# A change to a kernel

A Trainium2 kernel in raw Bass for eight cores. Each change is traced through the code before it is run; then its result is given, and at the end why.

## The inputs

From the reference program:

~~~python
kernel_name = 'mk_seq_preln_d1_jaxref_1024_73b811'
def setup_inputs(seed: int = 0):
    np.random.seed(seed)
    _w = jnp.asarray
    def _L0_attn_setup():
        import jax, jax.numpy as jnp
        import numpy as np
        B, S, D = (2, 2048, 1024)
        H, DH = (16, 64)
        WINDOW = 128
        key = jax.random.key(seed)
        k1, k2, k3 = jax.random.split(key, 3)
        x = jax.random.normal(k1, (B, S, D), dtype=jnp.float32)
        w_qkv = jax.random.normal(k2, (D, 3 * D), dtype=jnp.float32) * (1.0 / np.sqrt(D))
        w_out = jax.random.normal(k3, (D, D), dtype=jnp.float32) * (1.0 / np.sqrt(D))
        return {'x': x, 'w_qkv': w_qkv, 'w_out': w_out}
    _L0_attn_in = _L0_attn_setup()
    def _L0_ffn_setup():
        import jax, jax.numpy as jnp
        import numpy as np
        QB = 127.0
        EPS = 1e-05
        def _ste(x, q):
            return x + jax.lax.stop_gradient(q - x)
        def bitlinear(x, W, b):
            w_scale = jnp.clip(jnp.mean(jnp.abs(W)), EPS, None)
            Wq = _ste(W, jnp.clip(jnp.round(W / w_scale), -1.0, 1.0) * w_scale)
            x_scale = jnp.clip(jnp.max(jnp.abs(x), axis=-1, keepdims=True), EPS, None)
            xq = _ste(x, jnp.clip(jnp.round(x * (QB / x_scale)), -QB - 1.0, QB) * (x_scale / QB))
            return jnp.einsum('bnd,hd->bnh', xq, Wq) + b
        key = jax.random.key(seed)
        k0, k1, k2 = jax.random.split(key, 3)
        B, N, D = (8, 4096, 1024)
        H = int(D * 4.0)
        x = jax.random.normal(k0, (B, N, D), dtype=jnp.float32)
        W1 = jax.random.normal(k1, (H, D), dtype=jnp.float32) * 0.02
        b1 = jnp.zeros((H,), dtype=jnp.float32)
        W2 = jax.random.normal(k2, (D, H), dtype=jnp.float32) * 0.02
        b2 = jnp.zeros((D,), dtype=jnp.float32)
        return {'x': x, 'W1': W1, 'b1': b1, 'W2': W2, 'b2': b2}
    _L0_ffn_in = _L0_ffn_setup()
    _d = {
        "L0_attn_x": _L0_attn_in["x"],
        "L0_attn_w_qkv": _L0_attn_in["w_qkv"],
        "L0_attn_w_out": _L0_attn_in["w_out"],
        "L0_ffn_W1": _L0_ffn_in["W1"],
        "L0_ffn_b1": _L0_ffn_in["b1"],
        "L0_ffn_W2": _L0_ffn_in["W2"],
        "L0_ffn_b2": _L0_ffn_in["b2"],
    }
    _x0 = _d["L0_attn_x"]
    _d["L0_attn_x"] = jax.random.normal(jax.random.fold_in(jax.random.key(seed), 1), (16, 2048, 1024), dtype=_x0.dtype)
    del _x0
    return _d
~~~

## The kernel

This version passes the check below. Parts that the changes do not touch are left out, as marked.

~~~python
import numpy as np
import ml_dtypes
from contextlib import ExitStack
import concourse.bass as bass
import concourse.mybir as mybir
from concourse.bass_utils import run_bass_kernel_spmd
F32 = mybir.dt.float32
# ... lines 8 to 13 stand in the diff
B, S, D = 16, 2048, 1024
NCORES = 8
SEQ_PC = B // NCORES
T = 128
TPS = S // T
DC = D // 128
HN, DH = 16, 64
HF = 4096
NEG = -1.0e9
RND = 1536.0
BIG = 3.0e38
_SB_BASE = 16640
_SB_TOP = 229376
# ... lines 27 to 32 left out
def _build(nt):
    ntok = nt * T
    nstep = 4 * nt
    nc = bass.Bass("TRN2", target_bir_lowering=False)
    x_d = nc.dram_tensor("xc", [ntok, D], F32, kind="ExternalInput").ap()
    wqkv_d = nc.dram_tensor("wqkv", [D, 3 * D], F32, kind="ExternalInput").ap()
    wout_d = nc.dram_tensor("wout", [D, D], F32, kind="ExternalInput").ap()
    w1_d = nc.dram_tensor("w1t", [D, HF], F32, kind="ExternalInput").ap()
    w2_d = nc.dram_tensor("w2t", [HF, D], F32, kind="ExternalInput").ap()
# ... lines 42 to 48 stand in the diff
    cur = [_SB_BASE]
    def sb(name, n, dt, at=None):
        o = cur[0] if at is None else at
        o = (o + 31) & ~31
        h = nc._state.alloc_sbuf_tensor_at(name, [128, n], dt, offset=o)
        if at is None:
# ... lines 55 to 64 stand in the diff
    rstd2 = sb("rstd2", nt, F32)
    rsum = sb("rsum", 2 * nt, F32)
    cells = [sb("cells0", 48, F32), sb("cells1", 48, F32)]
    lnc = [sb("lnc0", 18, F32), sb("lnc1", 18, F32)]
    fqc = [sb("fqc0", 8, F32), sb("fqc1", 8, F32)]
    fhc = [sb("fhc0", 8, F32), sb("fhc1", 8, F32)]
    absc = sb("absc", 64, F32)
    W0 = (cur[0] + 63) & ~63
    cur[0] = W0
# ... lines 74 to 80 left out
    A2 = cur[0]
    xr = [sb("xr%d" % i, D, F32) for i in range(5)]
    xln = sb("xln", D, BF16)
    xlnT = [sb("xlnT%d" % i, D, BF16) for i in range(2)]
# ... lines 85 to 87 left out
    msc = [sb("msc%d" % i, D, F32) for i in range(2)]
    probs = [sb("probs%d" % i, D, BF16) for i in range(2)]
    PT = [sb("PT%d" % i, D, BF16) for i in range(2)]
# ... lines 91 to 97 stand in the diff
    assert cur[0] <= _SB_TOP, cur[0]
# ... lines 99 to 119 stand in the diff
            return ctx.enter_context(nc.psum_tensor(name, [128, n], dt)).ap()
        sc = [ps("sc0", 512, F32), ps("sc1", 512, F32)]
# ... lines 122 to 128 stand in the diff
            s = _Sem(name)
            s.h = ctx.enter_context(nc.semaphore(name))
            SEMS.append(s)
            return s
# ... lines 133 to 142 stand in the diff
        d_xt = sem("dT")
        d_tq = [sem("dQ%d" % i) for i in range(4)]
        QUEUE = {"pe": [], "dve": [], "act": [], "pool": [], "sp": []}
        def op(q, fn, waits=(), sig=True):
            s = ESEM[q] if sig else None
            QUEUE[q].append(([w for w in waits if w is not None], fn, s, 1))
            if s is None:
                return None
            s.n += 1
            return (s, s.n)
        def dma(q, out, in_, s, waits=()):
            QUEUE[q].append((
                [w for w in waits if w is not None],
                lambda e: e.dma_start(out=out, in_=in_), s, 16))
            s.n += 16
            return (s, s.n)
        def dma_tr(out, in_, s, waits=()):
            o = out.rearrange("p (c k) -> p c k", c=8)
            QUEUE["sp"].append((
                [w for w in waits if w is not None],
                lambda e: e.dma_start_transpose(out=o, in_=in_), s, 16))
            s.n += 16
            return (s, s.n)
        def mm(out, lhsT, rhs, start, stop, waits=(), sig=False):
            return op("pe", lambda e: e.matmul(out=out, lhsT=lhsT, rhs=rhs,
                                               start=start, stop=stop),
                      waits, sig)
        def tr(out, in_, ident, waits=(), sig=False):
            return op("pe", lambda e: e.transpose(out=out, in_=in_,
                                                  identity=ident), waits, sig)
        def act(out, in_, func, waits=(), bias=None, scale=None, accum=None):
# ... lines 174 to 182 left out
        def ts(q, out, in0, s1, s2, op0, op1=None, waits=()):
            if op1 is None:
                return op(q, lambda e: e.tensor_scalar(
                    out=out, in0=in0, scalar1=s1, scalar2=None, op0=op0), waits)
            return op(q, lambda e: e.tensor_scalar(
                out=out, in0=in0, scalar1=s1, scalar2=s2, op0=op0, op1=op1),
                waits)
        def tt(q, out, in0, in1, o, waits=()):
            return op(q, lambda e: e.tensor_tensor(out=out, in0=in0, in1=in1,
                                                   op=o), waits)
        def stt(out, in0, s, in1, op0, op1, waits=(), accum=None):
# ... lines 194 to 197 left out
            return op("dve", lambda e: e.scalar_tensor_tensor(
                out=out, in0=in0, scalar=s, in1=in1, op0=op0, op1=op1,
                accum_out=accum), waits)
        def red(out, in_, o, waits=(), absv=False):
            return op("dve", lambda e: e.tensor_reduce(
                out=out, in_=in_, axis=AX.X, op=o, apply_absolute_value=absv),
                waits)
        def recip(out, in_, waits=()):
            return op("dve", lambda e: e.reciprocal(out=out, in_=in_), waits)
        def vcopy(out, in_, waits=()):
            return op("dve", lambda e: e.tensor_copy(out=out, in_=in_), waits)
        def memset(q, ap_, val):
            return op(q, lambda e: e.memset(ap_, val))
        tk = {}
        def tok(*key):
            return tk.get(key if len(key) > 1 else key[0])
        tfree = [None, None]
        tturn = [0]
        def tbank():
            i = tturn[0]
            tturn[0] = 1 - i
# ... lines 219 to 225 stand in the diff
            s = t % 5
            tk["x", t] = dma("sp", xr[s], x_d[t * T:(t + 1) * T, :], d_x[s],
                             [tok("spill", t - 5), tok("sq", t - 5)])
        load_x(0)
        dma("sp", identb, identb_d, d_const)
# ... lines 231 to 241 left out
        npc = len(pieces)
        piece_ld = {}
        def piece_load(i):
            src, dst, key = pieces[i]
            piece_ld[i] = dma("sp", wst[i % 16], src, d_wst[i % 16],
                              [tok("cast", i - 16)])
        def piece_cast(i):
            src, dst, key = pieces[i]
# ... lines 250 to 253 left out
            else:
                v = act(dst, wst[i % 16], AF.Copy, w)
                tk[key + ("a",)] = v
            tk["cast", i] = v
        for i in range(16):
            piece_load(i)
# ... lines 260 to 274 stand in the diff
            for h in range(2):
# ... lines 276 to 310 stand in the diff
            w = [tok("xlnT", t), ffree[half], tok("w", g, "v"),
                 tok("w", g, "a")]
            for pr in range(4):
                col = g * D + (half * 4 + pr) * 128
                for c in range(DC):
# ... lines 316 to 321 left out
        def qk_ev(t, g, half):
            if g == 0:
                dst = qT[t % 2][:, half * 512:(half + 1) * 512]
            else:
                o = (t % 3) * D + half * 512
                dst = kT[:, o:o + 512]
# ... lines 328 to 331 left out
        def v_pe(t, half):
# ... lines 333 to 341 left out
        def v_ev(t, half):
            ffree[half] = act(vh[t % 3][:, half * 512:(half + 1) * 512],
                              fb[half], AF.Copy,
                              [tok("V", t, half), tok("AV", 4 * (t - 2) + 3)])
            tk["vh", t, half] = ffree[half]
# ... lines 347 to 354 left out
        def s_pe(j):
# ... lines 356 to 359 left out
            for pp in range(2):
                pr = 2 * c + pp
                for o in range(2):
                    p = mm(sc[o][:, pp * 256:pp * 256 + n],
# ... lines 364 to 366 left out
                           sig=(pp == 1 and o == 1))
# ... lines 368 to 394 left out
        def ex(j, hh):
# ... lines 396 to 399 left out
            v = act(probs[j % 2][:, hh * 256:hh * 256 + n],
                    msc[j % 2][:, hh * 256:hh * 256 + n], AF.Exp,
                    [tok("ttr", j, hh), tok("T", j - 2), tok("rcp", t - 2, 1)],
                    bias=cl[:, col:col + 1], scale=-1.0,
                    accum=cl[:, 16 + col:17 + col])
            if hh == 3:
                tk["EXP", j] = v
        def t_pe(j):
# ... lines 408 to 414 stand in the diff
                    i = hh * 2 + k
                    p = tr(tb[b][:, i * 128:(i + 1) * 128],
                           probs[j % 2][:, i * 128:(i + 1) * 128], identb, w,
                           sig=(hh == 3 and k == nb - 1))
# ... lines 419 to 432 stand in the diff
                blocks = [t]
            elif t % 3 == 0:
# ... lines 435 to 440 left out
            for hh in range(4):
                h = 4 * c + hh
                for k, bt in enumerate(blocks):
                    i = hh * 2 + k
                    p = mm(av[:, h * 64:(h + 1) * 64],
# ... lines 446 to 448 left out
                           sig=(hh == 3 and k == len(blocks) - 1))
                    w = ()
            tk["AV", j] = p
        def norm(t, half):
# ... lines 453 to 457 left out
            r = cl[:, 32 + 8 * half:40 + 8 * half]
            tk["N", t, half] = tt(
                "dve",
                attn[:, half * 512:(half + 1) * 512].rearrange(
                    "p (h d) -> p h d", h=8),
# ... lines 463 to 483 stand in the diff
            for c in range(DC):
                o = c * D + half * 512
                p = mm(dst, attnT[:, c * 128:(c + 1) * 128], wout[:, o:o + 512],
                       c == 0, c == DC - 1, w if c == 0 else (),
                       sig=(c == DC - 1))
            tk["O", t, half] = p
        def resid(t, half, src):
            x = xr[t % 5][:, half * 512:(half + 1) * 512]
            v = stt(x, src, 1.0, x, ALU.mult, ALU.add,
                    [tok("O", t, half), tok("xln", t)],
                    accum=rsum[:, 2 * t + half:2 * t + half + 1])
            tk["R", t, half] = v
            return v
        def ln2_sum(t):
            a = tt("dve", rsum[:, 2 * t:2 * t + 1], rsum[:, 2 * t:2 * t + 1],
                   rsum[:, 2 * t + 1:2 * t + 2], ALU.add,
                   [tok("R", t, 0), tok("R", t, 1)])
            tk["nmean", t] = ts("dve", nmean[:, t:t + 1],
                                rsum[:, 2 * t:2 * t + 1], -1.0 / D, None,
                                ALU.mult, waits=[a])
        def ln2_sq(t):
            tk["sq", t] = act(junk, xr[t % 5], AF.Square,
                              [tok("R", t, 0), tok("R", t, 1),
                               tok("nmean", t)],
                              bias=nmean[:, t:t + 1],
                              accum=ssq[:, t:t + 1])
        def spill(t):
            tk["spill", t] = dma("pool", x1_d[t * T:(t + 1) * T, :], xr[t % 5],
                                 d_sp[t % 5],
                                 [tok("R", t, 0), tok("R", t, 1)])
        def ln2_rstd(t0, t1):
            a = act(rstd2[:, t0:t1], ssq[:, t0:t1], AF.Ln,
                    [tok("sq", t1 - 1), tok("konst")], scale=1.0 / D,
                    bias=c_eps)
            a = act(rstd2[:, t0:t1], rstd2[:, t0:t1], AF.Exp, [a], scale=-0.5)
            for t in range(t0, t1):
                tk["rstd2", t] = a
        tasks = [("a1", i) for i in range(32)]
# ... lines 522 to 524 left out
        tasks += [("q2", i) for i in range(32)]
        ntask = len(tasks)
        task_ld = {}
        def task_src(kind, i):
            if kind in ("a1", "q1"):
# ... lines 530 to 544 stand in the diff
            a = ts("dve", wsc[:, o:o + 1], tbf[b][:, 0:1], 1.0 / (HF * D), 1e-5,
                   ALU.mult, ALU.max, [p])
            tfree[b] = a
            ts("dve", wsc[:, o + 1:o + 2], wsc[:, o:o + 1], 0.5, None,
               ALU.mult, waits=[a])
            ts("dve", wsc[:, o + 2:o + 3], wsc[:, o:o + 1], -0.5, None,
# ... lines 551 to 564 stand in the diff
                    o = (i // 4) * HF + (i % 4) * D
# ... lines 566 to 594 stand in the diff
                    [tok("xc", t), tok("hb", t - 2, 7)], absv=True)
            a = ts("dve", c[:, 1:2], c[:, 0:1], rstd2[:, t:t + 1], 1e-5,
                   ALU.mult, ALU.max, [a, tok("rstd2", t)])
            r = recip(c[:, 2:3], c[:, 1:2], [a])
            r = ts("dve", c[:, 3:4], c[:, 2:3], rstd2[:, t:t + 1], 127.0,
                   ALU.mult, ALU.mult, [r])
# ... lines 601 to 633 stand in the diff
                fhc[t % 2][:, r:r + 1], hbuf[:, r * 1024:(r + 1) * 1024],
                ALU.max, [tok("gelu", t, 2 * r + 1), tok("out", t - 2)],
                absv=True)
        def fh(t):
            c = fhc[t % 2]
            a = red(c[:, 4:5], c[:, 0:4], ALU.max, [tok("hmax", t, 3)])
            a = ts("dve", c[:, 4:5], c[:, 4:5], 1e-5, None, ALU.max, waits=[a])
            r = recip(c[:, 5:6], c[:, 4:5], [a])
            tk["fh", t] = ts("dve", c[:, 6:7], c[:, 5:6], 127.0, None,
                             ALU.mult, waits=[r])
            tk["s2", t] = ts("dve", c[:, 7:8], c[:, 4:5], wsc[:, 8:9], None,
                             ALU.mult, waits=[a, tok("thr", 1)])
        def rnd(t, r):
# ... lines 647 to 653 stand in the diff
                                hq[:, r * 1024:(r + 1) * 1024], -RND, None,
                                ALU.add, waits=[tok("rnd", t, r)])
        def tq(t, r):
            tk["hqT", t, r] = dma_tr(hqT[:, r * 1024:(r + 1) * 1024],
                                     hqb[:, r * 1024:(r + 1) * 1024], d_tq[r],
                                     [tok("hq", t, r), tok("W2", t - 1)])
        def w2_pe(t, k0, k1):
            p = None
            for k in range(k0, k1):
# ... lines 663 to 667 left out
                for n in range(2):
                    p = mm(av[:, n * 512:(n + 1) * 512],
                           hqT[:, k * 128:(k + 1) * 128],
                           W2q[:, k * D + n * 512:k * D + (n + 1) * 512],
                           k == 0, k == 31, w, sig=(k == 31 and n == 1))
                    w = ()
            if k1 == 32:
                tk["W2", t] = p
        def out(t):
# ... lines 677 to 866 stand in the diff
            def body(eng):
                seen = {}
# ... lines 869 to 879 left out
        with nc.Block() as block:
# ... lines 881 to 884 left out
            block.sync(run("sp"))
    mybir.codegen_inst_isa_subclasses(nc)
# ... lines 887 to 899 stand in the diff
    x = np.ascontiguousarray(np.asarray(L0_attn_x, dtype=np.float32))
    wqkv = np.ascontiguousarray(np.asarray(L0_attn_w_qkv, dtype=np.float32))
    wout = np.ascontiguousarray(np.asarray(L0_attn_w_out, dtype=np.float32))
    w1t = np.ascontiguousarray(np.asarray(L0_ffn_W1, dtype=np.float32).T)
# ... lines 904 to 910 stand in the diff
    nc = _NC_CACHE[nt]
    in_maps = []
    for c in range(NCORES):
        xs = np.ascontiguousarray(
# ... lines 915 to 921 stand in the diff
    return np.concatenate(
        [r["y"].reshape(SEQ_PC, S, D) for r in res.results], axis=0)
~~~

## The check

Each version is built for the chip and then run in the instruction-level simulator with its race detector on. The run must end, and the outputs must be finite and agree with the reference within bounds. A version can fail by a data race, a semaphore race, a deadlock, NaN or inf, wrong values, a read of memory that it has not written, or a refusal by the build. The simulator fills memory that was never written with NaN and refuses most reads of bytes that still belong to an earlier tile.

## Change 1, to the kernel above

~~~diff
--- before.py
+++ after.py
@@ -8,6 +8,7 @@
 BF16 = mybir.dt.bfloat16
 F16 = mybir.dt.float16
 F8 = mybir.dt.float8e4
+U8 = mybir.dt.uint8
 AF = mybir.ActivationFunctionType
 ALU = mybir.AluOpType
 AX = mybir.AxisListType
@@ -42,7 +43,6 @@
     b1_d = nc.dram_tensor("b1", [HF], F32, kind="ExternalInput").ap()
     b2_d = nc.dram_tensor("b2", [D], F32, kind="ExternalInput").ap()
     identb_d = nc.dram_tensor("identb", [128, 128], BF16, kind="ExternalInput").ap()
-    identh_d = nc.dram_tensor("identh", [128, 128], F16, kind="ExternalInput").ap()
     masks_d = nc.dram_tensor("masks", [128, 384], F32, kind="ExternalInput").ap()
     y_d = nc.dram_tensor("y", [ntok, D], F32, kind="ExternalOutput").ap()
     x1_d = nc.dram_tensor("x1sp", [ntok, D], F32, kind="Internal").ap()
@@ -55,10 +55,9 @@
             cur[0] = o + n * mybir.dt.size(dt)
         return h.ap()
     identb = sb("identb", 128, BF16)
-    identh = sb("identh", 128, F16)
     masks = sb("masks", 384, F32)
     konst = sb("konst", 8, F32)
-    c_eps, c_rnd, c_nrnd = konst[:, 0:1], konst[:, 1:2], konst[:, 2:3]
+    c_eps, c_rnd = konst[:, 0:1], konst[:, 1:2]
     wsc = sb("wsc", 12, F32)
     nmean = sb("nmean", nt, F32)
     ssq = sb("ssq", nt, F32)
@@ -91,7 +90,9 @@
     attn = sb("attn", D, BF16)
     attnT = sb("attnT", D, BF16)
     stg = [sb("stg%d" % i, D, F32) for i in range(2)]
-    tern = sb("tern", D, BF16)
+    stg += [sb("stg%d" % i, D, F32, at=W0 + 48 * 1024 + (i - 2) * 4096)
+            for i in range(2, 6)]
+    tern = [sb("tern%d" % i, D, U8) for i in range(2)]
     junk = sb("junk", D, BF16)
     ones = sb("ones", 128, F32, at=cur[0])
     cur[0] += 512
@@ -99,21 +100,19 @@
     cur[0] = A0
     b1b = sb("b1b", HF, F32)
     b2b = sb("b2b", D, F32)
-    x1r = [sb("x1r%d" % i, D, F32) for i in range(4)]
-    xcb = [sb("xcb%d" % i, D, F32) for i in range(2)]
-    xq = sb("xq", D, F16)
-    xqT = sb("xqT", D, BF16)
+    hbuf = sb("hbuf", HF, F32)
+    hb = [sb("hb%d" % i, 512, F32) for i in range(4)]
     assert cur[0] <= A1, cur[0]
     cur[0] = A1
-    hbuf = sb("hbuf", HF, F32)
-    assert cur[0] <= A2
-    cur[0] = A2
-    hb = [sb("hb%d" % i, 512, F32) for i in range(4)]
     hq = sb("hq", HF, F16)
     hqT = sb("hqT", HF, BF16)
-    yb = [sb("yb%d" % i, D, F32) for i in range(2)]
-    assert cur[0] <= _SB_TOP
-    xqb = xq.bitcast(BF16)
+    assert cur[0] <= A2
+    x1r = [xr[2], xr[3], xr[4], xr[0]]
+    xcb = stg[0:2]
+    xq = xln.bitcast(F16)
+    xqT = xlnT[0]
+    yb = msc
+    xqb = xln
     hqb = hq.bitcast(BF16)
     with ExitStack() as ctx:
         def ps(name, n, dt):
@@ -122,7 +121,6 @@
         av = ps("av", 1024, F32)
         fb = [ps("f0", 512, F32), ps("f1", 512, F32)]
         tb = [ps("tA", 1024, BF16), ps("tB", 1024, BF16)]
-        tbh = [tb[0].bitcast(F16), tb[1].bitcast(F16)]
         tbf = [tb[0].bitcast(F32), tb[1].bitcast(F32)]
         SEMS = []
         def sem(name):
@@ -133,10 +131,12 @@
         ESEM = {"pe": sem("sP"), "dve": sem("sV"), "act": sem("sA"),
                 "pool": sem("sG")}
         d_const = sem("dC")
-        d_bias = sem("dB")
+        d_bias = [sem("dB%d" % i) for i in range(5)]
+        d_xlnT = [sem("dU%d" % i) for i in range(2)]
+        d_at = sem("dA")
         d_wst = [sem("dW%d" % i) for i in range(16)]
         d_x = [sem("dX%d" % i) for i in range(5)]
-        d_stg = [sem("dS%d" % i) for i in range(2)]
+        d_stg = [sem("dS%d" % i) for i in range(6)]
         d_sp = [sem("dP%d" % i) for i in range(5)]
         d_x1 = [sem("dL%d" % i) for i in range(4)]
         d_y = [sem("dY%d" % i) for i in range(2)]
@@ -219,7 +219,6 @@
             return i
         k1 = memset("pool", c_eps, 1e-5)
         k1 = memset("pool", c_rnd, RND)
-        k1 = memset("pool", c_nrnd, -RND)
         tk["konst"] = k1
         tk["ones"] = memset("pool", ones, 1.0)
         def load_x(t):
@@ -260,15 +259,13 @@
             if i == 1:
                 load_x(1)
             if i == 3:
-                dma("sp", identh, identh_d, d_const, [tk["cb"]])
-                tk["ch"] = (d_const, d_const.n)
-                dma("sp", masks, masks_d, d_const, [tk["ch"]])
+                dma("sp", masks, masks_d, d_const, [tk["cb"]])
                 tk["cm"] = (d_const, d_const.n)
             if i == 7:
                 load_x(2)
             if i == 11:
                 load_x(3)
-        def ln1(t):
+        def ln1_stats(t):
             x = xr[t % 5]
             c = lnc[t % 2]
             a = None
@@ -276,35 +273,28 @@
                 a = op("dve", lambda e, o=c[:, 6 * h:6 * h + 6],
                        i=x[:, h * 512:(h + 1) * 512]: e.bn_stats(out=o, in_=i),
                        [tok("x", t), tok("xln", t - 2), tok("ln", t - 2)])
-            a = op("dve", lambda e: e.bn_aggr(out=c[:, 12:14], in_=c[:, 0:12]),
-                   [a])
-            b = act(c[:, 14:15], c[:, 13:14], AF.Ln, [a, tok("konst")],
-                    bias=c_eps)
-            b = act(c[:, 15:16], c[:, 14:15], AF.Exp, [b], scale=-0.5)
-            tk["ln", t] = b
-            v = op("dve", lambda e: e.scalar_tensor_tensor(
+            tk["mv", t] = op("dve", lambda e: e.bn_aggr(
+                out=c[:, 12:14], in_=c[:, 0:12]), [a])
+        def ln1_rstd(t):
+            c = lnc[t % 2]
+            b = act(c[:, 14:15], c[:, 13:14], AF.Ln,
+                    [tok("mv", t), tok("konst")], bias=c_eps)
+            tk["ln", t] = act(c[:, 15:16], c[:, 14:15], AF.Exp, [b],
+                              scale=-0.5)
+        def ln1_nmr(t):
+            c = lnc[t % 2]
+            tk["nmr", t] = op("dve", lambda e: e.scalar_tensor_tensor(
                 out=c[:, 16:17], in0=c[:, 12:13], scalar=-1.0,
-                in1=c[:, 15:16], op0=ALU.mult, op1=ALU.mult), [b])
-            tk["nmr", t] = v
+                in1=c[:, 15:16], op0=ALU.mult, op1=ALU.mult), [tok("ln", t)])
         def xln_(t):
             c = lnc[t % 2]
             tk["xln", t] = ts("pool", xln, xr[t % 5], c[:, 15:16], c[:, 16:17],
                               ALU.mult, ALU.add,
                               [tok("nmr", t), tok("ln", t), tok("x", t),
-                               tok("X", t - 1)])
-        def x_pe(t):
-            b = tbank()
-            for c in range(DC):
-                p = tr(tb[b][:, c * 128:(c + 1) * 128],
-                       xln[:, c * 128:(c + 1) * 128], identb,
-                       [tok("xln", t), tfree[b], tok("cb")] if c == 0 else (),
-                       sig=(c == DC - 1))
-            tk["X", t] = p
-            tk["xb", t] = b
-        def x_ev(t):
-            b = tk["xb", t]
-            tk["xlnT", t] = tfree[b] = act(
-                xlnT[t % 2], tb[b], AF.Copy, [tok("X", t), tok("V", t - 2, 1)])
+                               tok("xlnT", t - 1)])
+        def x_tr(t):
+            tk["xlnT", t] = dma_tr(xlnT[t % 2], xln, d_xlnT[t % 2],
+                                   [tok("xln", t), tok("V", t - 2, 1)])
         ffree = [None, None]
         def qk_pe(t, g, half):
             p = None
@@ -408,7 +398,7 @@
             t = j // 4
             nb = 1 if t % TPS == 0 else 2
             b = tbank()
-            w = [tok("EXP", j), tfree[b]]
+            w = [tok("EXP", j), tfree[b], tok("cb")]
             p = None
             for hh in range(4):
                 for k in range(nb):
@@ -419,14 +409,16 @@
                     w = ()
             tk["T", j] = p
             tk["tbk", j] = b
-        def pt_ev(j):
+        def pt_ev(j, on_act=False):
             b = tk["tbk", j]
             if (j // 4) % TPS == 0:
                 o = PT[j % 2].rearrange("p (h n) -> p h n", h=4)[:, :, 0:128]
                 i = tb[b].rearrange("p (h n) -> p h n", h=4)[:, :, 0:128]
             else:
                 o, i = PT[j % 2], tb[b]
-            tk["PT", j] = tfree[b] = vcopy(o, i, [tok("T", j), tok("AV", j - 2)])
+            w = [tok("T", j), tok("AV", j - 2)]
+            tk["PT", j] = tfree[b] = (act(o, i, AF.Copy, w) if on_act
+                                      else vcopy(o, i, w))
         def av_pe(j):
             t, c = j // 4, j % 4
             if t % TPS == 0:
@@ -463,21 +455,11 @@
                 av[:, half * 512:(half + 1) * 512].rearrange(
                     "p (h d) -> p h d", h=8),
                 r.unsqueeze(2).to_broadcast([128, 8, 64]), ALU.mult,
-                [a, tok("AV", 4 * t + 2 * half + 1), tok("AT", t - 1)])
-        def at_pe(t):
-            b = tbank()
-            p = None
-            for c in range(DC):
-                p = tr(tb[b][:, c * 128:(c + 1) * 128],
-                       attn[:, c * 128:(c + 1) * 128], identb,
-                       [tok("N", t, 0), tok("N", t, 1), tfree[b]]
-                       if c == 0 else (), sig=(c == DC - 1))
-            tk["AT", t] = p
-            tk["ab", t] = b
-        def at_ev(t):
-            b = tk["ab", t]
-            tk["attnT", t] = tfree[b] = act(
-                attnT, tb[b], AF.Copy, [tok("AT", t), tok("O", t - 1, 1)])
+                [a, tok("AV", 4 * t + 2 * half + 1), tok("attnT", t - 1)])
+        def at_tr(t):
+            tk["attnT", t] = dma_tr(attnT, attn, d_at,
+                                    [tok("N", t, 0), tok("N", t, 1),
+                                     tok("O", t - 1, 1)])
         def o_pe(t, half, dst, free):
             w = [tok("attnT", t), free, tok("w", 3, "v"), tok("w", 3, "a")]
             p = None
@@ -530,15 +512,23 @@
                 return w1_d[(i // 4) * 128:(i // 4 + 1) * 128,
                             (i % 4) * D:(i % 4 + 1) * D]
             return w2_d[i * 128:(i + 1) * 128, :]
+        def slot(n):
+            return n % 6 if n < 96 else n % 2
+        last_user = {}
+        prior = {}
+        for n in range(ntask):
+            prior[n] = last_user.get(slot(n))
+            last_user[slot(n)] = n
         def task_load(n):
-            if n < ntask:
-                kind, i = tasks[n]
-                task_ld[n] = dma("sp", stg[n % 2], task_src(kind, i),
-                                 d_stg[n % 2], [tok("task", n - 2)])
+            kind, i = tasks[n]
+            k = slot(n)
+            task_ld[n] = dma("sp", stg[k], task_src(kind, i), d_stg[k],
+                             [tok("task", prior[n]), tok("w", 3, "a"),
+                              tok("w", 3, "v")])
         def scale_pe(g):
             b = tbank()
             v = red(wsc[:, 10 + g:11 + g], absc[:, 32 * g:32 * g + 32],
-                    ALU.add, [tok("abs", g)])
+                    ALU.add, [tok("absa", g), tok("absv", g)])
             p = mm(tbf[b][:, 0:1], ones, wsc[:, 10 + g:11 + g], True, True,
                    [v, tfree[b], tok("ones")], sig=True)
             o = 5 * g
@@ -551,14 +541,25 @@
                ALU.mult, waits=[a])
             tk["thr", g] = ts("dve", wsc[:, o + 3:o + 4], wsc[:, o:o + 1],
                               1.0 / 127.0, None, ALU.mult, waits=[a])
+        def task_pool(n):
+            kind, i = tasks[n]
+            g = 0 if kind[1] == "1" else 1
+            tk["tern", n] = ts("pool", tern[n % 2], stg[slot(n)],
+                               wsc[:, 5 * g + 2:5 * g + 3], None, ALU.is_lt,
+                               waits=[task_ld[n], tok("thr", g),
+                                      tok("ternq", n % 2)])
         def task_run(n):
             kind, i = tasks[n]
-            s = stg[n % 2]
+            s = stg[slot(n)]
             g = 0 if kind[1] == "1" else 1
             if kind[0] == "a":
-                v = act(s, s, AF.Abs, [task_ld[n]],
-                        accum=absc[:, 32 * g + i:32 * g + i + 1])
-                tk["abs", g] = v
+                a = absc[:, 32 * g + i:32 * g + i + 1]
+                if n < 32 and n % 2 == 0:
+                    v = red(a, s, ALU.add, [task_ld[n]], absv=True)
+                    tk["absv", g] = v
+                else:
+                    v = act(s, s, AF.Abs, [task_ld[n]], accum=a)
+                    tk["absa", g] = v
                 tk["task", n] = v
             else:
                 if g == 0:
@@ -566,29 +567,36 @@
                     dst = W1q[:, o:o + D]
                 else:
                     dst = W2q[:, i * D:(i + 1) * D]
-                a = ts("dve", tern, s, wsc[:, 5 * g + 2:5 * g + 3], None,
-                       ALU.is_lt, waits=[task_ld[n], tok("thr", g),
-                                         tok("tern")])
                 v = op("dve", lambda e, th=wsc[:, 5 * g + 1:5 * g + 2]:
                        e.scalar_tensor_tensor(
-                           out=dst, in0=s, scalar=th, in1=tern, op0=ALU.is_gt,
-                           op1=ALU.subtract, saturate=False),
-                       [a, tok("w", 3, "a"), tok("w", 3, "v")])
-                tk["tern"] = v
+                           out=dst, in0=s, scalar=th, in1=tern[n % 2],
+                           op0=ALU.is_gt, op1=ALU.subtract, saturate=False),
+                       [tok("tern", n), tok("w", 3, "a"), tok("w", 3, "v")]
+                       + [tok("task", k) for k in range(90, 96) if g == 1])
+                tk["ternq", n % 2] = v
                 tk["task", n] = v
                 tk["wq", g] = v
-            task_load(n + 2)
         def load_x1(t, waits=()):
             s = t % 4
             tk["x1", t] = dma("sp", x1r[s], x1_d[t * T:(t + 1) * T, :], d_x1[s],
                               [tok("spill", t), tok("out", t - 4)] + list(waits))
-        def front_pool(t):
+        def load_bias(i):
+            if i < 4:
+                tk["b1", i] = dma("sp", b1b[:, i * D:(i + 1) * D],
+                                  b1_d[i * D:(i + 1) * D].partition_broadcast(
+                                      128), d_bias[i], [tok("V", nt - 1, 1)])
+            else:
+                tk["b2"] = dma("sp", b2b, b2_d.partition_broadcast(128),
+                               d_bias[4], [tok("V", nt - 1, 1)])
+        def front_pool(t, waits=()):
+            tk["xc", t] = ts("pool", xcb[t % 2], x1r[t % 4], nmean[:, t:t + 1],
+                             None, ALU.add,
+                             waits=[tok("x1", t), tok("nmean", t),
+                                    tok("xq", t - 2)] + list(waits))
+        def add_bias(t):
             x = x1r[t % 4]
-            a = ts("pool", xcb[t % 2], x, nmean[:, t:t + 1], None, ALU.add,
-                   waits=[tok("x1", t), tok("nmean", t), tok("xq", t - 2)])
-            tk["xc", t] = a
             tk["xbias", t] = tt("pool", x, x, b2b, ALU.add,
-                                [tok("bias"), a])
+                                [tok("b2"), tok("xc", t)])
         def front_dve(t):
             c = fqc[t % 2]
             a = red(c[:, 0:1], xcb[t % 2], ALU.max,
@@ -601,33 +609,40 @@
             tk["dq", t] = ts("dve", c[:, 4:5], c[:, 1:2], wsc[:, 3:4], None,
                              ALU.mult, waits=[a, tok("thr", 0)])
             a = ts("dve", xq, xcb[t % 2], c[:, 3:4], RND,
-                   ALU.mult, ALU.add, [r, tok("xqT", t - 1)])
+                   ALU.mult, ALU.add,
+                   [r, tok("xqT", t - 1) if t else tok("xlnT", nt - 1)])
             tk["xq", t] = ts("dve", xqb, xq, -RND, None, ALU.add, waits=[a])
         def xt(t):
             tk["xqT", t] = dma_tr(xqT, xqb, d_xt,
-                                  [tok("xq", t), tok("W1", t - 1, 7)])
+                                  [tok("xq", t), tok("W1", t - 1, 7),
+                                   tok("V", nt - 2, 1)])
         ub = [sc[0], sc[1], fb[0], fb[1]]
         ufree = [None] * 4
+        def ubank(t, u):
+            return (2, 3, 2, 3, 2, 3, 0, 1)[u] if t == 0 else u % 4
         def w1_pe(t, u):
-            w = [tok("xqT", t), ufree[u % 4], tok("wq", 0)]
+            b = ubank(t, u)
+            w = [tok("xqT", t), ufree[b], tok("wq", 0)]
             p = None
             for c in range(DC):
                 o = c * HF + u * 512
-                p = mm(ub[u % 4], xqT[:, c * 128:(c + 1) * 128],
+                p = mm(ub[b], xqT[:, c * 128:(c + 1) * 128],
                        W1q[:, o:o + 512], c == 0, c == DC - 1,
                        w if c == 0 else (), sig=(c == DC - 1))
             tk["W1", t, u] = p
         def pre_gelu(t, u):
             c = fqc[t % 2]
-            tk["hb", t, u] = ufree[u % 4] = stt(
-                hb[u % 4], ub[u % 4], c[:, 4:5], b1b[:, u * 512:(u + 1) * 512],
+            b = ubank(t, u)
+            tk["hb", t, u] = ufree[b] = stt(
+                hb[u % 4], ub[b], c[:, 4:5], b1b[:, u * 512:(u + 1) * 512],
                 ALU.mult, ALU.add,
-                [tok("W1", t, u), tok("dq", t), tok("bias"),
+                [tok("W1", t, u), tok("dq", t), tok("b1", u // 2),
+                 tok("V", nt - 1, 1),
                  tok("gelu", t, u - 4) if u >= 4 else tok("gelu", t - 1, u + 4)])
         def gelu(t, u):
             tk["gelu", t, u] = act(
                 hbuf[:, u * 512:(u + 1) * 512], hb[u % 4], AF.Gelu,
-                [tok("hb", t, u), tok("hmax", t - 1, u // 2),
+                [tok("hb", t, u), tok("V", nt - 1, 1), tok("hmax", t - 1, u // 2),
                  tok("rnd", t - 1, u // 2)])
         def hmax(t, r):
             tk["hmax", t, r] = red(
@@ -647,7 +662,7 @@
             tk["rnd", t, r] = act(
                 hq[:, r * 1024:(r + 1) * 1024],
                 hbuf[:, r * 1024:(r + 1) * 1024], AF.Identity,
-                [tok("fh", t), tok("hqT", t - 1, r)],
+                [tok("fh", t), tok("hqT", t - 1, r), tok("O", nt - 1, 1)],
                 bias=c_rnd, scale=fhc[t % 2][:, 6:7])
         def unoff(t, r):
             tk["hq", t, r] = ts("dve", hqb[:, r * 1024:(r + 1) * 1024],
@@ -677,190 +692,241 @@
             tk["out", t] = stt(yb[t % 2], av, fhc[t % 2][:, 7:8], x1r[t % 4],
                                ALU.mult, ALU.add,
                                [tok("W2", t), tok("s2", t), tok("xbias", t),
-                                tok("y", t - 2)])
+                                tok("y", t - 2), tok("EXP", nstep - 1)])
             tk["y", t] = dma("sp", y_d[t * T:(t + 1) * T, :], yb[t % 2],
                              d_y[t % 2], [tok("out", t)])
-        ln1(0)
+        ln1_stats(0)
+        ln1_rstd(0)
+        ln1_nmr(0)
         xln_(0)
+        x_tr(0)
         for i in range(8):
             piece_cast(i)
-        x_pe(0)
-        x_ev(0)
-        ln1(1)
-        for i in range(16, npc):
-            piece_load(i) if i < 24 else None
-            if i - 8 < 16:
-                piece_cast(i - 8)
-        qk_pe(0, 0, 0)
-        qk_ev(0, 0, 0)
-        qk_pe(0, 0, 1)
-        qk_ev(0, 0, 1)
+        ln1_stats(1)
+        ln1_rstd(1)
+        ln1_nmr(1)
         xln_(1)
-        qk_pe(0, 1, 0)
-        qk_ev(0, 1, 0)
-        qk_pe(0, 1, 1)
-        qk_ev(0, 1, 1)
+        x_tr(1)
+        for i in range(16, 24):
+            piece_load(i)
+        for i in range(8, 16):
+            piece_cast(i)
+        for g in range(2):
+            for h in range(2):
+                qk_pe(0, g, h)
+                qk_ev(0, g, h)
         for i in range(24, npc):
             piece_load(i)
         for i in range(16, 24):
             piece_cast(i)
         s_pe(0)
         ttr(0)
-        v_pe(0, 0)
-        v_ev(0, 0)
-        v_pe(0, 1)
-        v_ev(0, 1)
-        x_pe(1)
-        x_ev(1)
-        ln1(2)
-        xln_(2)
+        for h in range(2):
+            v_pe(0, h)
+            v_ev(0, h)
+        ln1_stats(2)
         for hh in range(4):
             ex(0, hh)
         load_x(4)
-        task_load(0)
-        task_load(1)
         for i in range(24, npc):
             piece_cast(i)
-        tn = [0]
-        def unit(t, c, h):
-            if c == 0 and t + 1 < nt:
-                return (lambda: qk_pe(t + 1, 0, h)), (lambda: qk_ev(t + 1, 0, h))
-            if c == 1 and t + 1 < nt:
-                return (lambda: qk_pe(t + 1, 1, h)), (lambda: qk_ev(t + 1, 1, h))
+        at_step = [[] for _ in range(nstep)]
+        n = 0
+        for j in range(1, nstep):
+            k = 1
+            if j < 40 and j % 3 == 0:
+                k = 2
+            elif 40 <= j < 80 and j % 8 == 5:
+                k = 2
+            for _ in range(k):
+                if n < ntask:
+                    at_step[j].append(n)
+                    n += 1
+        assert n == ntask
+        assert max(j for j in range(nstep) if at_step[j]) <= nstep - 10
+        to_load = list(range(ntask))
+        for n in range(6):
+            task_load(to_load.pop(0))
+        def fill(t, c, h):
+            last = t + 1 == nt
             if c == 2 and t >= 1:
                 def res():
                     ffree[h] = resid(t - 1, h, fb[h])
                 return (lambda: o_pe(t - 1, h, fb[h], ffree[h])), res
-            if c == 3 and t + 1 < nt:
+            if c == 2:
+                return None, None
+            if not last:
+                if c < 2:
+                    return ((lambda: qk_pe(t + 1, c, h)),
+                            (lambda: qk_ev(t + 1, c, h)))
                 return (lambda: v_pe(t + 1, h)), (lambda: v_ev(t + 1, h))
-            return None, None
+            u = {0: 0, 1: 2, 3: 4}[c] + h
+            def mms():
+                ufree[2 + h] = ffree[h]
+                w1_pe(0, u)
+            def ev():
+                if u < 4:
+                    pre_gelu(0, u)
+                    ffree[h] = ufree[2 + h]
+            return mms, ev
         prev_ev = None
         for j in range(nstep):
             t, c = j // 4, j % 4
-            f1, e1 = unit(t, c, 0)
-            f2, e2 = unit(t, c, 1)
+            f1, e1 = fill(t, c, 0)
+            f2, e2 = fill(t, c, 1)
             nxt = j + 1 < nstep
+            mine = at_step[j]
+            late = t == nt - 1
+            if j >= 1:
+                for _ in at_step[j - 1]:
+                    if to_load:
+                        task_load(to_load.pop(0))
+            for n in mine:
+                if n == 32:
+                    scale_pe(0)
+                if n == 96:
+                    scale_pe(1)
+                if tasks[n][0][0] == "q":
+                    task_pool(n)
+            if c == 0 and 1 <= t and t + 3 < nt:
+                load_x(t + 3)
             if nxt:
                 s_pe(j + 1)
                 ttr(j + 1)
             if prev_ev is not None:
                 prev_ev()
-            if c == 0 and t >= 1:
-                pass
-            if c == 1 and t >= 1:
-                at_pe(t - 1)
-                at_ev(t - 1)
-            if c == 2 and t + 2 < nt and t >= 1:
-                x_pe(t + 2)
-                x_ev(t + 2)
-            elif c == 2 and t == 0:
-                x_pe(2)
-                x_ev(2)
             if nxt:
                 ex(j + 1, 0)
                 ex(j + 1, 1)
             if f1 is not None:
                 f1()
-                e1()
-            if tn[0] < ntask and j >= 1:
-                kind, i = tasks[tn[0]]
-                if kind == "q1" and i == 0:
-                    scale_pe(0)
-                if kind == "q2" and i == 0:
-                    scale_pe(1)
-                task_run(tn[0])
-                tn[0] += 1
+                e1() if c != 2 and not late else None
+            for n in mine:
+                if tasks[n][0][0] == "a":
+                    task_run(n)
+            if c == 1:
+                for n in mine:
+                    if tasks[n][0][0] == "q":
+                        task_run(n)
             if nxt:
                 ex(j + 1, 2)
                 ex(j + 1, 3)
             if j >= 1:
                 av_pe(j - 1)
-                if c == 0:
-                    norm(t - 1, 1)
-                if c == 2:
-                    norm(t, 0)
+            if c == 0 and t >= 1:
+                norm(t - 1, 1)
+                at_tr(t - 1)
+            if c == 2 and f1 is not None:
+                e1()
+            if c == 2:
+                norm(t, 0)
             t_pe(j)
-            pt_ev(j)
+            pt_ev(j, on_act=(c == 3 and any(n >= 96 for n in mine)))
+            if late and c != 2:
+                e1()
             if f2 is not None:
                 f2()
             prev_ev = e2
-            if c == 3 and t >= 1:
-                ln2_sum(t - 1)
-                ln2_sq(t - 1)
-                spill(t - 1)
-                if t + 4 < nt:
-                    load_x(t + 4)
+            if c != 1:
+                for n in mine:
+                    if tasks[n][0][0] == "q":
+                        task_run(n)
+            if c == 0:
+                if t >= 2:
+                    ln2_sum(t - 2)
+                    ln2_sq(t - 2)
+                if t + 2 < nt:
+                    ln1_rstd(t + 2)
+                    ln1_nmr(t + 2)
+                    xln_(t + 2)
+                    x_tr(t + 2)
+                if t >= 2:
+                    spill(t - 2)
             if c == 3 and t + 3 < nt:
-                ln1(t + 3)
-                xln_(t + 3)
-        if prev_ev is not None:
-            prev_ev()
-        while tn[0] < ntask:
-            task_run(tn[0])
-            tn[0] += 1
+                ln1_stats(t + 3)
+            if t == nt - 2:
+                if c == 0:
+                    load_x1(0)
+                if c == 1:
+                    ln2_rstd(0, nt - 4)
+                    load_x1(1)
+                    front_pool(0, [tok("task", n) for n in
+                                   range(ntask - 2, ntask)])
+                if c == 2:
+                    front_dve(0)
+                    front_pool(1)
+                if c == 3:
+                    xt(0)
+                    for i in range(5):
+                        load_bias(i)
+            if late:
+                if c == 0:
+                    load_x1(2)
+                    front_dve(1)
+                if c == 2:
+                    for u in range(4):
+                        gelu(0, u)
+        ufree[0] = ufree[1] = tok("TTR", nstep - 1)
         lt = nt - 1
         av_pe(nstep - 1)
+        for u in (4, 5):
+            pre_gelu(0, u)
         norm(lt, 1)
-        at_pe(lt)
-        at_ev(lt)
+        at_tr(lt)
+        xt(1)
+        for u in (6, 7):
+            w1_pe(0, u)
+            pre_gelu(0, u)
+        hmax(0, 0)
+        hmax(0, 1)
+        for u in range(4, 8):
+            gelu(0, u)
         for h in range(2):
-            o_pe(lt, h, fb[h], ffree[h])
-            ffree[h] = resid(lt, h, fb[h])
-        ln2_sum(lt)
-        ln2_sq(lt)
-        spill(lt)
-        ln2_rstd(0, nt)
-        done_a = [tok("O", lt, 1), tok("R", lt, 1), tok("sq", lt),
-                  tok("task", ntask - 1)]
-        dma("sp", b1b, b1_d.partition_broadcast(128), d_bias, done_a)
-        dma("sp", b2b, b2_d.partition_broadcast(128), d_bias,
-            [(d_bias, 16)])
-        tk["bias"] = (d_bias, d_bias.n)
-        for t in range(4):
-            load_x1(t, done_a if t == 0 else ())
-        for u in range(4):
-            ufree[u] = None
-        ufree[0] = ufree[1] = tok("TTR", nstep - 1)
-        ufree[2], ufree[3] = ffree
-        op("act", lambda e: e.activation(out=hq[:, 0:1], in_=c_eps,
-                                         func=AF.Copy),
-           [tok("spill", t) for t in range(nt - 5, nt)] + done_a)
-        op("dve", lambda e: e.tensor_copy(out=yb[0][:, 0:1], in_=c_eps),
-           [tok("spill", t) for t in range(nt - 5, nt)] + done_a)
-        for t in range(2):
-            front_pool(t)
-        front_dve(0)
-        tk["out", -1] = tok("N", lt, 1)
-        xt(0)
-        front_dve(1)
-        for it in range(-1, nt):
-            w1t = it + 1
-            if it >= 0:
-                for r in range(4):
-                    tq(it, r)
+            o_pe(lt, h, av[:, h * 512:(h + 1) * 512], tok("N", lt, 1))
+            resid(lt, h, av[:, h * 512:(h + 1) * 512])
+        hmax(0, 2)
+        hmax(0, 3)
+        fh(0)
+        for r in range(4):
+            rnd(0, r)
+            unoff(0, r)
+        for t in (lt - 1, lt):
+            ln2_sum(t)
+            ln2_sq(t)
+            spill(t)
+        tk["out", -1] = tok("R", lt, 1)
+        for t in range(3):
+            add_bias(t)
+        front_pool(2)
+        front_dve(2)
+        for it in range(nt):
+            for r in range(4):
+                tq(it, r)
             if it >= 1:
                 out(it - 1)
-                if it + 3 < nt:
-                    load_x1(it + 3)
-            if w1t < nt:
+            if it + 3 < nt:
+                load_x1(it + 3)
+            if it + 1 < nt:
                 for u in range(8):
-                    w1_pe(w1t, u)
-                    pre_gelu(w1t, u)
-                    gelu(w1t, u)
+                    w1_pe(it + 1, u)
+                    pre_gelu(it + 1, u)
+                    gelu(it + 1, u)
                     if u % 2 == 1 and u >= 3:
-                        hmax(w1t, u // 2 - 1)
-                hmax(w1t, 3)
-                fh(w1t)
+                        hmax(it + 1, u // 2 - 1)
+                hmax(it + 1, 3)
+                fh(it + 1)
                 for r in range(4):
-                    rnd(w1t, r)
-                    unoff(w1t, r)
+                    rnd(it + 1, r)
+                    unoff(it + 1, r)
+            if it == 1:
+                ln2_rstd(nt - 4, nt)
             if it + 2 < nt:
                 xt(it + 2)
                 if it + 3 < nt:
                     front_pool(it + 3)
+                    add_bias(it + 3)
                     front_dve(it + 3)
-            if it >= 0:
-                w2_pe(it, 0, 32)
+            w2_pe(it, 0, 32)
         out(nt - 1)
         QUEUE["sp"].append(([tok("y", nt - 2), tok("y", nt - 1)], None, None, 0))
         def run(q):
@@ -887,13 +953,12 @@
     return nc
 def _consts():
     identb = np.eye(128, dtype=ml_dtypes.bfloat16)
-    identh = np.eye(128, dtype=np.float16)
     a = np.arange(128)[:, None]
     b = np.arange(128)[None, :]
     m_prev = np.where(b > a, 0.0, NEG).astype(np.float32)
     m_cur = np.where(b <= a, 0.0, NEG).astype(np.float32)
     masks = np.concatenate([m_prev, m_cur, m_prev], axis=1)
-    return identb, identh, np.ascontiguousarray(masks)
+    return identb, np.ascontiguousarray(masks)
 _NC_CACHE = {}
 def kernel(L0_attn_x, L0_attn_w_qkv, L0_attn_w_out, L0_ffn_W1, L0_ffn_b1,
            L0_ffn_W2, L0_ffn_b2):
@@ -904,7 +969,7 @@
     w2t = np.ascontiguousarray(np.asarray(L0_ffn_W2, dtype=np.float32).T)
     b1 = np.ascontiguousarray(np.asarray(L0_ffn_b1, dtype=np.float32))
     b2 = np.ascontiguousarray(np.asarray(L0_ffn_b2, dtype=np.float32))
-    identb, identh, masks = _consts()
+    identb, masks = _consts()
     nt = SEQ_PC * TPS
     if nt not in _NC_CACHE:
         _NC_CACHE[nt] = _build(nt)
@@ -915,7 +980,7 @@
             x[c * SEQ_PC:(c + 1) * SEQ_PC].reshape(SEQ_PC * S, D))
         in_maps.append({
             "xc": xs, "wqkv": wqkv, "wout": wout, "w1t": w1t, "w2t": w2t,
-            "b1": b1, "b2": b2, "identb": identb, "identh": identh,
+            "b1": b1, "b2": b2, "identb": identb,
             "masks": masks,
         })
     res = run_bass_kernel_spmd(nc, in_maps, core_ids=list(range(NCORES)))
~~~

### Trace

1. The diff in order.
- `U8` is added. The `identh` tensor and `c_nrnd` go.
- `stg` grows to six tiles. Tiles 2 to 5 lie at `W0 + 48*1024`, 4096 bytes apart. `tern` becomes two U8 tiles.
- The phase B tiles move. `x1r` is now `xr[2], xr[3], xr[4], xr[0]`, `xcb` is `stg[0:2]`, `xq` and `xqb` are `xln`, `xqT` is `xlnT[0]`, and `yb` is `msc`.
- Semaphores are split for bias and stg, and added for the xln and attn transposes.
- `ln1` is split. The PE transposes of xln and attn become `dma_tr` on SP.
- `pt_ev` may run on ScalarE. `slot`, `prior` and `task_pool` are new, and task loads run six ahead.
- Bias loads, `front_pool`, `ubank` and further waits are rearranged.
- The main loop is rewritten. `load_x(t + 3)` stands at the start of c == 0, and `spill(t - 2)` at the end of c == 0.

2. Operand legality. `tern` in U8 receives `is_lt` results of 0 or 1 from a GpSimd `tensor_scalar` in SBUF, and VectorE reads them. The Trainium skill ("DVE: scalar operands, raw-bit mode, write accounting and state across instructions") describes conversion of stream elements on load, integers included. `pt_ev` on ScalarE reads PSUM and writes SBUF, which is a legal path. The transposes move 2-byte data from SBUF to SBUF over 128 partitions, all issued from SP, so they form one stream. Nothing here points to a refusal.

3. Prologue order on SP. `x_tr(0)` waits for `xln_(0)`, which needs `ln` from ScalarE and `nmr` from VectorE. Both are queued before any cast that follows. `piece_load(16..23)` waits for casts 0 to 7, already queued. `piece_load(24..31)` waits for casts 8 to 15, also queued. No cycle appears.

4. Schedule count with nt = 32, nstep = 128 and ntask = 128. Steps 1 to 39 give 39 + 13 = 52 tasks. Steps 40 to 79 give 40 + 5 = 45 (the extra ones at 45, 53, 61, 69, 77), total 97. The remaining 31 tasks end at j = 110. The assert asks for at most 118, so it holds.

5. `load_x` against the slots. The function takes `s = t % 5` and the waits `[tok("spill", t - 5), tok("sq", t - 5)]`. `tok` is `tk.get(...)`, evaluated when the call is traced. A key not yet set gives None, and `dma` drops it through `[w for w in waits if w is not None]`.
Tiles 0 to 3 are loaded in the prologue, and `load_x(4)` stays as a context line before the main loop. The loop then has `if c == 0 and 1 <= t and t + 3 < nt: load_x(t + 3)`. At t = 1 (j = 4) this issues `load_x(4)` again into `xr[4]`. Its waits are for tile -1, hence none. Two DMAs write the same bytes and the second does not wait on the first. The data are equal, but the Trainium skill ("DMA: Bandwidth & Descriptors") says two DMAs on the same queue are not ordered without a completion wait. Other SP entries between them, such as `x_tr(3)`'s predecessors, might supply an order through other waits, so this first suspicion is left as possible only.

6. The next trip, t = 2, j = 8. `load_x(5)` writes `xr[0]` and looks up ("spill", 0) and ("sq", 0). Where are they set? `ln2_sq(t - 2)` and `spill(t - 2)` stand under `if c == 0: ... if t >= 2`, at the end of the step. For tile 0 that is the end of j = 8, after the call to `load_x(5)` at its start. Both keys are absent, so the DMA goes out with no wait of its own.
Could an earlier SP entry order it? `resid(0, 0)` is traced at j = 6 and `resid(0, 1)` at j = 7 through `prev_ev`. Earlier SP waits may well cover those VectorE operations. They cannot cover `spill(0)`, which is put in the Pool queue after this point in the trace, nor the Square of `xr[0]`. Each would have to be ordered either before the load (the load has no such wait) or after it.

7. Is the reader ordered after the load? `spill(0)` waits for ("R", 0, 0) and ("R", 0, 1) only, and `ln2_sq(0)` for those and `nmean`. Neither names `d_x[0]` at its second count. The next waiter on that count is `ln1_stats(5)` at t = 2, c = 3. So the load of tile 5 and the read of tile 0's x1 from `xr[0]` are unordered in both directions. If the load lands first, `x1sp` receives raw x of tile 5 in rows of tile 0, and `ssq` is wrong too.

8. Middle trip, t = 15: `load_x(18)` writes `xr[3]`, which still holds tile 13. `spill(13)` comes at the end of the same step. Last trip, t = 28: `load_x(31)` writes `xr[1]`, and `spill(26)` comes at the end of that step. The same gap occurs every time from t = 2 on, with no trip that sets the key early.

9. Task staging. `slot(n)` is `n % 6` below 96 and `n % 2` from 96. Six loads are issued up front, then one per task executed, so load m + 6 is traced after task m. Below 96 the prior user is n - 6 and its token exists. For n = 96 and 97 the priors are 90 and 91, which are set. For n = 98 the prior is 96, but load 98 is traced after task 92, so `tok("task", 96)` is None. Load 98 then writes `stg[0]` with no wait for task 96, which must read tile 96 there. Loads 99 to 101 share this fault, and so do later ones, each being only two tiles apart in slots but up to six ahead in the queue. That is a second unordered overwrite.

10. W2q against the staging tiles. The allocation lines of the W0 region are left out. The q2 writes add waits on tasks 90 to 95, the last users of the six-slot scheme, which suits an overlap with `stg[2..5]`. No fault is claimed.

11. Phase B reload. `load_x1(0)` at t = 30, c = 0 writes `x1r[0] = xr[2]`, last holding tile 27, and waits for ("spill", 0) only. `spill(27)` is a DMA from t = 29, c = 0, and its count is not named. `load_x1(2)` into `xr[4]` comes right after `spill(29)` in the trace, also without its token. These are further possible races, met far later.

12. Is a deadlock met first? Up to j = 8 each wait refers to a token already traced, because absent ones are dropped. Queues drained in trace order with waits only on earlier entries cannot form a cycle. In addition the semaphore totals are counted by `s.n`, so values are reachable. No hang precedes the fault.

13. Weighing. Ranked by time, the repeated `load_x(4)` at j = 4 is possible. `load_x(5)` against `spill(0)` and the Square of `xr[0]` at j = 8 is certain on every schedule, since no edge runs either way. The `stg[0]` overwrite by load 98 follows much later. A race detector should stop at the xr slot before values are compared; without it the residual of early tiles would be replaced by raw x. The forecast is a data race in SBUF on `xr`.

Verdict before the run: it fails with a data race (chance of passing: 3 in 100).

### Result

The version failed with a data race.

~~~text
RaceCondition: Single-core race (core 0)
READ(xr0_80) without proper synchronization with prior op WRITE(xr0_80) that updates dX0 to 32, but this READ only waited on dX0 >= 16. The prior op is SDMA packets on HWDGE queue of SP (qSPDynamicHW) engines 0,1,2,3,4,5,6,7,8,9,10,11,12,13,14,15 (#60 on engine 0).
Prior Instruction I-19952 :  SP DMACopy out=[dt.float32@xr0_80_set:[[1024, 128], [1, 1024]]] in=[dt.float32@xc_set+655360:[[1024, 128], [1, 1024]]] queue=qSPDynamicHW mode=Copy oob_is_err=True cce_op=AluOpType.bypass single_packet=False ant_dge_precooked=True  update:S[dX0]+=16
Current Instruction I-16844 : ACT Activation out=[dt.bfloat16@junk_110_set:[[1024, 128], [1, 1024]], dt.float32@ssq_48_set:[[32, 128], [1, 1]]] in=[dt.float32@xr0_80_set:[[1024, 128], [1, 1024]], dt.float32@nmean_47_set:[[32, 128], [1, 1]], 1, 0] func=ActivationFunctionType.Square  update:S[sA]++1
~~~

## Trying a fix

Steps 6 and 7 found it: I-19952 (source offset 655360, tile 5, dX0 to 32) is `load_x(5)`; I-16844 is tile 0's Square, counting 16. The load must follow `spill` and `ln2_sq`. Steps 5, 9 and 11 need ordering too, as do `xt(1)` and `add_bias(2)`.

~~~diff
--- before.py
+++ after.py
@@ -580,5 +580,7 @@
             s = t % 4
             tk["x1", t] = dma("sp", x1r[s], x1_d[t * T:(t + 1) * T, :], d_x1[s],
-                              [tok("spill", t), tok("out", t - 4)] + list(waits))
+                              [tok("spill", t), tok("out", t - 4)] + list(waits)
+                              + [tok(k, nt - 5 + t) for k in ("spill", "sq")
+                                 if t < 4])
         def load_bias(i):
             if i < 4:
@@ -779,7 +781,6 @@
             late = t == nt - 1
             if j >= 1:
-                for _ in at_step[j - 1]:
-                    if to_load:
-                        task_load(to_load.pop(0))
+                while to_load and tok("task", prior[to_load[0]]) is not None:
+                    task_load(to_load.pop(0))
             for n in mine:
                 if n == 32:
@@ -789,6 +790,4 @@
                 if tasks[n][0][0] == "q":
                     task_pool(n)
-            if c == 0 and 1 <= t and t + 3 < nt:
-                load_x(t + 3)
             if nxt:
                 s_pe(j + 1)
@@ -843,4 +842,6 @@
                 if t >= 2:
                     spill(t - 2)
+                    if t + 3 < nt:
+                        load_x(t + 3)
             if c == 3 and t + 3 < nt:
                 ln1_stats(t + 3)
@@ -874,8 +875,8 @@
         norm(lt, 1)
         at_tr(lt)
-        xt(1)
         for u in (6, 7):
             w1_pe(0, u)
             pre_gelu(0, u)
+        xt(1)
         hmax(0, 0)
         hmax(0, 1)
@@ -896,7 +897,7 @@
             spill(t)
         tk["out", -1] = tok("R", lt, 1)
+        front_pool(2)
         for t in range(3):
             add_bias(t)
-        front_pool(2)
         front_dve(2)
         for it in range(nt):
~~~

`load_x(5)` to `load_x(31)` now find both tokens, and tile 4 loads once. Loads from 98 wait for task n - 2, still a step before use. `load_x1` waits for tiles 27 to 30, `xt(1)` for `W1` unit 7, `add_bias(2)` for `xc`. Every added wait names earlier-traced work, so no cycle arises. Left-out waits and the W0 overlap remain the risk; a pass is likelier than not. Chance of passing: 77 in 100.

The patched version failed with a data race.

~~~text
RaceCondition: Single-core race (core 0)
WRITE(junk_110) without proper synchronization with prior op WRITE(junk_110) which is Activation instruction #885, but this WRITE is only synchronized with Activation instructions through #884.
Prior Instruction I-18433 : ACT Activation out=[dt.bfloat16@junk_110_set:[[1024, 128], [1, 1024]], dt.float32@ssq_48_set+30:[[32, 128], [1, 1]]] in=[dt.float32@xr0_80_set:[[1024, 128], [1, 1024]], dt.float32@nmean_47_set+30:[[32, 128], [1, 1]], 1, 0] func=ActivationFunctionType.Square  update:S[sA]++1
Current Instruction I-18435 : ACT Activation out=[dt.bfloat16@junk_110_set:[[1024, 128], [1, 1024]], dt.float32@ssq_48_set+31:[[32, 128], [1, 1]]] in=[dt.float32@xr1_81_set:[[1024, 128], [1, 1024]], dt.float32@nmean_47_set+31:[[32, 128], [1, 1]], 1, 0] func=ActivationFunctionType.Square  update:S[sA]++1
~~~

### A second try, on top of the first

The first fault is gone: no load of an `xr` tile is named any more, and another fault it hid now shows. I-18433 is the Square of tile 30 (`ssq` column 30, `xr0`), I-18435 that of tile 31 (column 31, `xr1`). Both write `junk`. The changed line `for t in (lt - 1, lt):` traces two `ln2_sq` calls with no other ScalarE entry between them. The waits of `ln2_sq` name only `R` and `nmean`, so tile 31 is synchronized through Activation #884 while tile 30 is #885; queue order alone does not satisfy the detector. In the loop, tokens of later work supplied that order. The repair can make each Square wait for the previous one. Inside `ln2_sq`, `tok("sq", t - 1)` covers every call; for tile 0 it is absent.

~~~diff
--- before.py
+++ after.py
@@ -487,5 +487,5 @@
             tk["sq", t] = act(junk, xr[t % 5], AF.Square,
                               [tok("R", t, 0), tok("R", t, 1),
-                               tok("nmean", t)],
+                               tok("nmean", t), tok("sq", t - 1)],
                               bias=nmean[:, t:t + 1],
                               accum=ssq[:, t:t + 1])
~~~

The wait names sA at #885, an earlier entry of the same queue, so it closes the overwrite of `junk` and cannot block. Later same-engine rewrites on printed lines carry tokens: `hb` through `gelu`, `yb` through `y`, `xcb` through `xq`, `fhc` through `out`. The remaining risk is phase B, which this run had only begun, and the waits left out of `w2_pe`. Chance of passing: 83 in 100.

The patched version passed the check.

The pass confirms that the detector sees no unordered pair left and that the outputs agree; the patched version was not run on a chip. The patch cures the reported overwrite with one real edge. On printed lines `junk` is only written, so the edge protects no shown result: as far as those lines show, it only quiets the check. The fault that a chip could meet, the early `load_x`, is removed by the first try. The first try gives up prefetch lead: `load_x` follows `spill`, and from 98 staging runs two ahead, not six. No run tested its staging, `load_x1`, `xt(1)` and `add_bias` hunks alone.

## Why change 1 failed

The rule comes from the code: `tk.get` gives None for a key set later in the trace, and `dma` drops that wait. The passing kernel called `load_x(t + 4)` just after `ln2_sq(t - 1)` and `spill(t - 1)`, so the tokens existed.

The second message gives another rule, the detector's: ScalarE's queue order does not excuse two writes of the same bytes; a wait or an explicit drain must cover the first, directly or through other waits. In the passing kernel `at_ev(lt)` ran on ScalarE between the last two Squares, and `R` depended on it through `attnT` and `O`. The change moved that transpose to a DMA and traced the two Squares in one loop.

A chip could meet the first fault. SP and ACT run independently and order only through semaphores, as the Trainium skill ("Trainium Architecture — The Big Picture") says. Tile 5's raw x could enter `ssq` and `x1sp` (not run).

The trace in hindsight. Steps 6 and 7 decided the first result.

Step 5 was right to leave its pair open, and the first try goes too far where it says that step 5 needs ordering. `task_load(6)`, traced at j = 2, makes SP wait for task 0, which waited for `task_ld[0]`, a DMA queued on SP after the first `load_x(4)`. A DMA engine's completion increment lands only after the earlier writes of that engine, and both DMAs run on all 16 engines. So the first `load_x(4)` has landed before the second is issued at j = 4. The repeated load was needless, and no message names `xr4`.

Step 3's pieces 24 to 31 rest on a left-out count.

The trace missed `xt(1)` ahead of `w1_pe(0, 7)`, `add_bias(2)` ahead of `front_pool(2)`, and the two Squares on `junk`. The second run reported the last of these. The faults of steps 9 and 11 stand in the code, but no run reported them; the patched version has none of these.

To carry over. When a change moves a call in a kernel whose wait tokens are looked up as the code is traced, check that each token the call needs is already set there, or that another wait gives the same order, because a missing key silently drops the wait.
